# A change to a kernel

A Trainium2 kernel in raw Bass. Each change is traced through the code before it is run; then its result is given, and at the end why.

## The inputs

The reference program's inputs, by name, type and shape:

~~~text
x: float32 [12500, 64]
src: int32 [400000]
dst: int32 [400000]
edge_type_64: int32 [400000]
edge_weight1: float32 [400000, 1]
L0_gnn_W1: float32 [128, 64]
L0_gnn_b1: float32 [64]
L0_gnn_W2: float32 [64, 64]
L0_gnn_b2: float32 [64]
L0_gnn_Wg: float32 [64, 64]
L0_gnn_bg: float32 [64]
L1_gnn_W_attn: float32 [64, 128]
L1_gnn_b_attn: float32 [64]
L1_gnn_w_out: float32 [64]
L2_gnn_W1: float32 [64, 64]
L2_gnn_as1: float32 [64]
L2_gnn_ad1: float32 [64]
L2_gnn_b1: float32 [64]
L2_gnn_bn_gamma: float32 [64]
L2_gnn_bn_beta: float32 [64]
L2_gnn_bn_mean: float32 [64]
L2_gnn_bn_var: float32 [64]
L2_gnn_W2: float32 [64, 64]
L2_gnn_as2: float32 [64]
L2_gnn_ad2: float32 [64]
L2_gnn_b2: float32 [64]
L3_gnn_basis: float32 [64, 64, 64]
L3_gnn_comp: float32 [64, 64]
L3_gnn_bias: float32 [64]
L3_gnn_res_w: float32 [64, 64]
L3_gnn_res_b: float32 [64]
L3_gnn_gamma: float32 [64]
L3_gnn_beta: float32 [64]
~~~

## The kernel

This version passes the check below. Parts that the changes do not touch are left out, as marked.

~~~python
from contextlib import ExitStack, contextmanager
import concourse.bass as bass
from concourse import mybir
F32 = mybir.dt.float32
BF16 = mybir.dt.bfloat16
I32 = mybir.dt.int32
ALU = mybir.AluOpType
ACT = mybir.ActivationFunctionType
AX = mybir.AxisListType.X
P = 128
N = 12500
E = 400000
D = 64
R = 64
K = -(-N // P)
# ... lines 16 to 19 left out
RING = 3
# ... lines 21 to 30 left out
ROW = D + 2
PART = 16
PARTS = [(k, min(k + PART, K)) for k in range(0, K, PART)]
HALF = PART // 2
# ... lines 35 to 69 left out
def bc(ap, axis, shape):
    return ap.unsqueeze(axis).to_broadcast(shape)
def program(nc, x, src, dst, ety, ew, W, out):
# ... lines 73 to 93 left out
    with ctx:
        ctx.enter_context(nc.allow_non_contiguous_dma(reason="columns of one element per partition"))
        def sb(c, name, shape, dt=F32):
            return c.enter_context(nc.sbuf_tensor(name, shape, dt))
# ... lines 98 to 110 left out
        def pool_dma_sem(name):
            return ctx.enter_context(nc.semaphore(name))
# ... lines 113 to 119 left out
        nonempty = sb(ctx, "nonempty", [P, K])
# ... lines 121 to 127 left out
        real = sb(ctx, "real", [P, K])
        acc_landed = [pool_dma_sem(f"acc_landed{a}") for a in range(ACCS)]
        with phase() as c:
# ... lines 131 to 161 left out
            s_g1, s_g2, s_lq = (pool_dma_sem(n) for n in ("samples_gathered", "runs_gathered", "lastq_gathered"))
# ... lines 163 to 183 left out
            def _(act):
# ... lines 185 to 190 left out
                rest = N - 127 * K
                act.dma_start(xv[127:128, 0:rest * D],
                              x[127 * K:N, :].rearrange("(p k) f -> p (k f)", k=rest)).then_inc(s_x, 16)
# ... lines 194 to 252 left out
            def _(dve):
# ... lines 254 to 266 left out
                step(dve.tensor_scalar(real[:, :], nid[:, :], float(N), None, ALU.is_lt))
# ... lines 268 to 272 left out
                step(dve.tensor_tensor(cmp1, bc(frow[:, :], 1, [P, K, P]), bc(nid[:, :], 2, [P, K, P]), ALU.is_lt))
                step(dve.tensor_reduce(cnt[:, :], cmp1, AX, ALU.add))
# ... lines 275 to 278 left out
                step(dve.tensor_tensor(smps, smps, bc(nid[:, :], 2, [P, K, NSMP]), ALU.is_lt))
                step(dve.tensor_reduce(cnt[:, :], smps, AX, ALU.add))
# ... lines 281 to 292 left out
                step(dve.tensor_tensor(lt, lt, bc(nid[:, :], 2, [P, K, T]), ALU.is_lt))
                step(dve.tensor_reduce(cnt[:, :], lt, AX, ALU.add))
# ... lines 295 to 299 left out
                step(dve.tensor_tensor(nonempty[:, :], end[:, :], start[:, :], ALU.is_gt))
                step(dve.tensor_scalar(end[:, :], end[:, :], 1.0, 0.0, ALU.subtract, ALU.max))
                dve.tensor_copy(last_i[:, :], end[:, :]).then_inc(s_la, 1)
                step(dve.tensor_scalar(tmp[:, :], nonempty[:, :], -SKIP, SKIP, ALU.mult, ALU.add))
# ... lines 304 to 311 left out
        def projection(tag, c, h_in, w, bias, cols, tab, off):
# ... lines 313 to 343 left out
            def put(dve, step, g):
                k0, k1 = HALVES[g]
                dve.wait_ge(s_mm, g + 1)
                for n, k in enumerate(range(k0, k1, per_bank)):
                    m = min(per_bank, k1 - k)
                    ps = bank[2 + 2 * (g % 2) + n][:, 0:m * cols].rearrange("p (k f) -> p k f", k=m)
                    step(dve.tensor_tensor(tab[:, k:k + m, off:off + cols], ps, bc(bias, 1, [P, m, cols]), ALU.add))
            return turn, copy, multiply, put, s_o
        def halves(q):
            return [g for g, (k, _) in enumerate(HALVES) if PARTS[q][0] <= k < PARTS[q][1]]
        def node_block(tag, collect=None, load=None, update=None, act_update=None, norm=False, proj=None):
            with phase() as c:
                m = sb(c, f"{tag}_m", [P, K])
                sq = sb(c, f"{tag}_sq", [P, PART, D])
                s_all = [pool_dma_sem(f"{tag}_collected{q}") for q in range(len(PARTS))] if collect is not None else None
                s_x, s_cen, s_sq, s_var, s_std, s_tab = (sem(f"{tag}_{n}") for n in (
                    "updated", "centred", "squared", "var_done", "std_done", "table_stored"))
                if proj:
                    turn, copy, multiply, put, s_o = projection(tag, c, *proj["of"])
                    s_sc = pool_dma_sem(f"{tag}_scattered")
                block = c.enter_context(nc.Block())
                @block.gpsimd
                def _(pool):
                    if collect is not None:
                        for q, (k0, k1) in enumerate(PARTS):
                            for k in range(k0, k1):
                                pool.indirect_dma_start(
                                    out=collect[:, k, :], out_offset=None, in_=state_d,
                                    in_offset=bass.IndirectOffsetOnAxis(ap=last_i[:, k:k + 1], axis=0))\
                                    .then_inc(s_all[q], 16)
                    if proj:
                        target, source = proj["scatter"]
                        for g, (k0, k1) in enumerate(HALVES):
# ... lines 377 to 389 left out
                def _(sp):
# ... lines 391 to 399 left out
                    for q in range(len(PARTS) + 2):
                        if load and q < len(PARTS):
# ... lines 402 to 409 left out
                def _(pe):
                    if proj:
                        for q in range(len(PARTS)):
# ... lines 413 to 418 left out
                def _(act):
                    for q, (k0, k1) in enumerate(PARTS):
                        if act_update:
                            act_update(act, q, k0, k1)
                        if norm:
                            act.wait_ge(s_cen, q + 1)
                            act.activation(sq[:, 0:k1 - k0, :], x_sb[:, k0:k1, :], ACT.Square).then_inc(s_sq, 1)
# ... lines 426 to 431 left out
                def _(dve):
# ... lines 433 to 440 left out
                    for q, (k0, k1) in enumerate(PARTS):
                        xq, mq = x_sb[:, k0:k1, :], m[:, k0:k1]
                        wide = [P, k1 - k0, D]
                        if collect is not None:
                            dve.wait_ge(s_all[q], 16 * (k1 - k0))
                        if update:
                            update(dve, step, q, k0, k1)
                        if norm:
                            step(dve.tensor_reduce(mq, xq, AX, ALU.add))
                            step(dve.tensor_scalar(mq, mq, 1.0 / D, None, ALU.mult))
                            dve.tensor_tensor(xq, xq, bc(mq, 2, wide), ALU.subtract).then_inc(s_cen, 1)
# ... lines 452 to 454 left out
                            step(dve.tensor_reduce(mq, sq[:, 0:k1 - k0, :], AX, ALU.add))
# ... lines 456 to 458 left out
                            step(dve.tensor_tensor(xq, xq, bc(mq, 2, wide), ALU.mult))
# ... lines 460 to 462 left out
                    put_part(len(PARTS) - 1)
        def layernorm(dve, act, step, sq, m, s_var, s_std, part):
            if part == "act":
# ... lines 466 to 468 left out
            step(dve.tensor_reduce(m[:, :], x_sb[:, :, :], AX, ALU.add))
            step(dve.tensor_scalar(m[:, :], m[:, :], 1.0 / D, None, ALU.mult))
            step(dve.tensor_tensor(x_sb[:, :, :], x_sb[:, :, :], bc(m[:, :], 2, [P, K, D]), ALU.subtract))
            step(dve.tensor_tensor(sq, x_sb[:, :, :], x_sb[:, :, :], ALU.mult))
            step(dve.tensor_reduce(m[:, :], sq, AX, ALU.add))
# ... lines 474 to 476 left out
            step(dve.tensor_tensor(x_sb[:, :, :], x_sb[:, :, :], bc(m[:, :], 2, [P, K, D]), ALU.mult))
# ... lines 478 to 482 left out
        with phase() as c:
# ... lines 484 to 490 left out
            def _(sp):
# ... lines 492 to 498 left out
                sp.dma_start(bias_pair[:, D:2 * D], bc(W["L0_gnn_b1"], 0, [P, D])).then_inc(s_w, 16)
# ... lines 500 to 525 left out
        with phase() as c:
# ... lines 527 to 529 left out
            sums = [sb(c, f"sums{r}", [P, T, D + 1]) for r in range(RING)]
# ... lines 531 to 543 left out
            to = sb(c, "to", [P, T])
            s_idx = [sem(f"e0_idx{r}") for r in range(RING)]
            s_g = [pool_dma_sem(f"e0_gathered{r}") for r in range(RING)]
# ... lines 547 to 564 left out
            def _(pool):
# ... lines 566 to 569 left out
                def scatter(j, r, t):
                    hold(pool, acc_landed[t % ACCS], j * (16 * T // ACCS) + 16 * (1 + t // ACCS))
                    pool.indirect_dma_start(
                        out=acc_d[t % ACCS], out_offset=bass.IndirectOffsetOnAxis(ap=idxs[r][:, t:t + 1], axis=0),
                        in_=sums[r][:, t, :], in_offset=None, compute_op=ALU.add).then_inc(acc_landed[t % ACCS], 16)
# ... lines 575 to 594 left out
            def _(act):
# ... lines 596 to 602 left out
                def body(j, r, n):
# ... lines 604 to 606 left out
                    act.activation(keep[:, :, 1:T],
                                   bc(cont[:, bass.ds(j * T + 1, T - 1)], 1, [P, D, T - 1]), ACT.Copy).then_inc(s_bt, 1)
                    relu(j, 0)
                    for g, (t0, m) in enumerate(GROUPS):
# ... lines 611 to 620 left out
                        act.activation(sums[r][:, t0:t0 + m, :], psC, ACT.Copy).then_inc(s_Co, 1)
                chunk_loop(act, body)
            @block.tensor
            def _(pe):
# ... lines 625 to 634 left out
                def body(j, r, n):
                    hold(pe, s_H, j + (1 + RING))
                    turn(j, 0)
                    for g, (t0, m) in enumerate(GROUPS):
# ... lines 639 to 656 left out
            def _(dve):
# ... lines 658 to 666 left out
                def body(j, r, n):
# ... lines 668 to 680 left out
                    for g, (t0, m) in enumerate(GROUPS):
                        b = g % 2
                        dve.wait_ge(s_B, j * NG + (g + 1))
                        step(dve.tensor_tensor(same[b][:, 0:m, :],
                                               bank[2 + b][:, 0:m * P].rearrange("p (t q) -> p t q", t=m),
                                               bc(srcf[:, t0:t0 + m], 2, [P, m, P]), ALU.is_equal))
                        step(dve.tensor_tensor(earlier[:, 0:m, :], same[b][:, 0:m, :],
                                               bc(below[:, :], 1, [P, m, P]), ALU.mult))
                        dve.tensor_reduce(dup[:, t0:t0 + m], earlier[:, 0:m, :], AX, ALU.add)
# ... lines 690 to 705 left out
        def store_out():
            with phase() as c:
# ... lines 708 to 710 left out
                def _(sp):
# ... lines 712 to 715 left out
                    rest = N - 127 * K
                    sp.dma_start(out[127 * K:N, :].rearrange("(p k) f -> p (k f)", k=rest),
                                 xv[127:128, 0:rest * D]).then_inc(s_out, 16)
                    sp.wait_ge(s_out, 64)
        def segments(tag, kind, table, idx_src, head, wrow, fin):
            width = {"attn": ROW + D, "gat": ROW, "rel": D}[kind]
            chans = D if kind == "rel" else D + 1
            with phase() as c:
# ... lines 724 to 746 left out
                s_g = [pool_dma_sem(f"{tag}_gathered{r}") for r in range(RING)]
# ... lines 748 to 787 left out
                def _(act):
                    act.wait_ge(s_ini, 1)
                    def body(j, r, n):
                        if kind == "attn":
# ... lines 792 to 795 left out
                            act.activation(keep[:, :, 1:T],
                                           bc(cont[:, bass.ds(j * T + 1, T - 1)], 1, [P, D, T - 1]),
# ... lines 798 to 804 left out
                        act.activation(decay[:, :, 1:T],
                                       bc(wd[:, 0, 1:T], 1, [P, chans, T - 1]), ACT.Copy).then_inc(s_dc, 1)
# ... lines 807 to 820 left out
                def _(dve):
# ... lines 822 to 837 left out
                    def body(j, r, n):
# ... lines 839 to 848 left out
                        if kind == "attn":
# ... lines 850 to 852 left out
                            step(dve.tensor_tensor(H[:, :, :], H[:, :, :], bc(wrow[:, :], 1, [P, T, D]), ALU.mult))
                            step(dve.tensor_reduce(logit[:, :], H[:, :, :], AX, ALU.add))
# ... lines 855 to 876 left out
                        step(dve.tensor_tensor(V[:, :, :].rearrange("p f t -> p t f"), G[r][:, :, 0:chans],
                                               bc(weight, 2, [P, T, chans]), ALU.mult))
# ... lines 879 to 896 left out
        def hand_on(tag, fin):
            with phase() as c:
# ... lines 899 to 908 left out
                s_u, s_fix = (pool_dma_sem(f"{tag}_{n}") for n in ("last_rows", "fixed"))
# ... lines 910 to 937 left out
                def _(dve):
# ... lines 939 to 942 left out
                    step(dve.tensor_reduce(tops[:, 0:1], t1[:, :], AX, ALU.max))
# ... lines 944 to 958 left out
        with phase() as w:
# ... lines 960 to 965 left out
            with phase() as c:
# ... lines 967 to 969 left out
                def _(sp):
                    sp.dma_start(w_raw[:, :], W["L1_gnn_W_attn"]).then_inc(s_w, 16)
                    sp.dma_start(bias1[:, D:2 * D], bc(W["L1_gnn_b_attn"], 0, [P, D])).then_inc(s_w, 16)
                    sp.dma_start(wout[:, :], bc(W["L1_gnn_w_out"], 0, [P, D])).then_inc(s_w, 16)
# ... lines 974 to 983 left out
            with phase() as c:
                tab = sb(c, "tab1", [P, K, ROW + 2 * D])
                A = [sb(c, f"A{b}", [P, ACCS, PART, D + 1]) for b in range(2)]
                cnt = sb(c, "edges_of", [P, PART])
                s_acc = [sem(f"acc_loaded{b}") for b in range(2)]
                def load(sp, q):
                    k0, k1 = PARTS[q]
# ... lines 991 to 994 left out
                def update(dve, step, q, k0, k1):
# ... lines 996 to 1001 left out
                    step(dve.tensor_tensor(B[:, 0, 0:n, 0:D], B[:, 0, 0:n, 0:D], bc(cnt[:, 0:n], 2, [P, n, D]),
# ... lines 1003 to 1013 left out
        with phase() as w:
# ... lines 1015 to 1023 left out
            with phase() as c:
# ... lines 1025 to 1028 left out
                def _(sp):
                    for i in range(2):
                        sp.dma_start(w2c[i][:, :], W[f"L2_gnn_W{i + 1}"]).then_inc(s_w, 16)
                    for n, t in rowsw.items():
                        sp.dma_start(t[:, :], bc(W[f"L2_gnn_{n}"], 0, [P, D])).then_inc(s_w, 16)
# ... lines 1034 to 1049 left out
            def conv_tables(conv, h_in):
                tab, ad = tabs[conv - 1], ads[conv - 1]
                def extra(dve, step, k0, k1):
                    n = k1 - k0
                    step(dve.memset(tab[:, k0:k1, D], 1.0))
                    for name, dest in ((f"ad{conv}", ad[:, k0:k1]), (f"as{conv}", tab[:, k0:k1, D + 1])):
                        step(dve.tensor_tensor(prod[:, 0:n, :], tab[:, k0:k1, 0:D],
                                               bc(rowsw[name][:, :], 1, [P, n, D]), ALU.mult))
                        step(dve.tensor_reduce(dest, prod[:, 0:n, :], AX, ALU.add))
# ... lines 1059 to 1061 left out
            with phase() as c:
                S = sb(c, "S1", [P, K, ROW])
                z = sb(c, "z1", [P, PART, D])
                den = sb(c, "den1", [P, PART])
                def update(dve, step, q, k0, k1):
                    n, ne = k1 - k0, nonempty[:, k0:k1]
                    d = den[:, 0:n]
                    step(dve.tensor_tensor(d, S[:, k0:k1, D], ne, ALU.mult))
# ... lines 1070 to 1072 left out
                    step(dve.tensor_tensor(z[:, 0:n, :], S[:, k0:k1, 0:D], bc(d, 2, [P, n, D]), ALU.mult))
                    step(dve.tensor_tensor(x_sb[:, k0:k1, :], x_sb[:, k0:k1, :], z[:, 0:n, :], ALU.add))
                node_block("n1", collect=S, update=update, norm=True, proj=conv_tables(1, x_sb))
            for conv in (1, 2):
# ... lines 1077 to 1080 left out
                with phase() as c:
                    S = sb(c, f"{tg}_S", [P, K, ROW])
                    m = sb(c, f"{tg}_mx", [P, PART])
                    own = sb(c, f"{tg}_own", [P, PART])
                    top = sb(c, f"{tg}_topn", [P, PART])
                    ab = sb(c, f"{tg}_abn", [P, 2, PART])
                    z = sb(c, f"{tg}_z", [P, PART, D])
# ... lines 1088 to 1092 left out
                    def update(dve, step, q, k0, k1):
                        n, ne = k1 - k0, nonempty[:, k0:k1]
                        o, t, mm, a, b = own[:, 0:n], top[:, 0:n], m[:, 0:n], ab[:, 0, 0:n], ab[:, 1, 0:n]
                        wide, zz = [P, n, D], z[:, 0:n, :]
                        tq, Sq = tab[:, k0:k1, 0:D], S[:, k0:k1, 0:D]
# ... lines 1098 to 1100 left out
                        step(dve.tensor_tensor(t, S[:, k0:k1, D + 1], ne, ALU.mult))
# ... lines 1102 to 1107 left out
                        step(dve.tensor_tensor(mm, S[:, k0:k1, D], b, ALU.mult))
# ... lines 1109 to 1111 left out
                        step(dve.tensor_tensor(ab[:, :, 0:n], ab[:, :, 0:n], bc(mm, 1, [P, 2, n]), ALU.mult))
                        step(dve.tensor_tensor(zz, Sq, bc(b, 2, wide), ALU.mult))
                        step(dve.tensor_tensor(tq, tq, bc(a, 2, wide), ALU.mult))
                        step(dve.tensor_tensor(zz, zz, tq, ALU.add))
                        step(dve.tensor_tensor(zz, zz, bc(rowsw[f"b{conv}"][:, :], 1, wide), ALU.add))
                        if conv == 1:
                            hq = h_mid[:, k0:k1, :]
                            step(dve.scalar_tensor_tensor(hq, zz, 0.0, bc(rowsw["bn_gamma"][:, :], 1, wide),
                                                          ALU.max, ALU.mult))
                            step(dve.tensor_tensor(hq, hq, bc(rowsw["bn_beta"][:, :], 1, wide), ALU.add))
# ... lines 1122 to 1124 left out
                    node_block(f"{tg}n", collect=S, update=update, act_update=act_update, norm=(conv == 2),
                               proj=conv_tables(2, h_mid) if conv == 1 else None)
        with phase() as w:
# ... lines 1128 to 1132 left out
            rows3 = {n: sb(w, f"row_{n}", [P, D]) for n in ("bias", "res_b", "gamma", "beta")}
            fin3 = sb(w, "fin3", [P, ROW])
            NB = R * D // 512
            with phase() as c:
# ... lines 1137 to 1147 left out
                def _(sp):
# ... lines 1149 to 1151 left out
                    for n, t in rows3.items():
                        sp.dma_start(t[:, :], bc(W[f"L3_gnn_{n}"], 0, [P, D])).then_inc(s_w, 16)
# ... lines 1154 to 1191 left out
            with phase() as c:
# ... lines 1193 to 1213 left out
                def _(pool):
                    step = Steps(pool, sem("order_l3t"), apart=True)
                    def body(t, b, n):
                        if since(t, 1):
                            hold(pool, s_t, t)
                        high, middle, high2, low = (xc[:, :, i, :] for i in range(4))
                        all_left = left[:, :, :]
                        step.chunk(t, 5)
                        step(pool.tensor_copy(all_left, x_sb[:, bass.ds(t * 2, 2), :]))
                        step(pool.tensor_copy(high, all_left))
                        step(pool.tensor_tensor(all_left, all_left, high, ALU.subtract))
                        pool.tensor_copy(high2, high)
                        step(pool.tensor_copy(middle, all_left))
                        step(pool.tensor_tensor(all_left, all_left, middle, ALU.subtract))
                        pool.tensor_copy(low, all_left).then_inc(s_cut, 1)
                    trips(pool, body)
                @block.tensor
                def _(pe):
                    def turn(t):
                        hold(pe, s_cut, t + 1)
                        for i in range(4):
                            ins = pe.transpose(turned_x[i // 2][:, i % 2 * P:(i % 2 + 1) * P],
                                               xc[:, i // 2, 2 * (i % 2):2 * (i % 2) + 2, :], identb[:, :])
                        ins.then_inc(s_t, 1)
                    def body(t, b, n):
                        hold(pe, s_lo, t + 1)
                        hold(pe, s_hi, t + 1)
                        for m in range(2 * NB):
                            h, q, e = m // NB, m % NB, m % 2
                            if m == 4 and not (isinstance(t, int) and t == TRIPS - 1):
                                turn(t + 1)
                            if m >= 4 or since(t, 1):
                                hold(pe, s_ev[e], t * NB + (m // 2 - 1))
                            for i, (xpart, wpart) in enumerate(((0, w_hh), (0, w_mm), (1, w_lh))):
                                ins = pe.matmul(bank[1 + m % 4][:, :],
                                                lhsT=xT[b][:, (2 * h + xpart) * P:(2 * h + xpart + 1) * P],
                                                rhs=wpart[:, q * 512:(q + 1) * 512], start=(i == 0), stop=(i == 2))
                            ins.then_inc(s_mm[e], 1)
                    turn(0)
                    trips(pe, body)
                def copies(eng, e, t, b, n, turned, copy):
                    for m in range(e, 2 * NB, 2):
                        h, q = m // NB, m % NB
                        if q == e and since(t, 2):
                            hold(eng, s_y[2 * b + h], n * 16)
                        eng.wait_ge(s_mm[e], t * NB + (m // 2 + 1))
                        copy(yb[2 * b + h][:, q * 512:(q + 1) * 512], bank[1 + m % 4][:, :]).then_inc(s_ev[e], 1)
                        if m // 2 == 3 and not (isinstance(t, int) and t == TRIPS - 1):
                            turned(t + 1, 1 - b)
                @block.scalar
                def _(act):
                    def turned(t, b):
                        act.wait_ge(s_t, t + 1)
                        act.activation(xT[b][:, 0:2 * P], turned_x[0], ACT.Copy).then_inc(s_lo, 1)
                    turned(0, 0)
                    trips(act, lambda t, b, n: copies(act, 0, t, b, n, turned,
                                                   lambda o, a: act.activation(o, a, ACT.Copy)))
                @block.vector
                def _(dve):
                    def turned(t, b):
                        dve.wait_ge(s_t, t + 1)
                        dve.tensor_copy(xT[b][:, 2 * P:4 * P], turned_x[1]).then_inc(s_hi, 1)
                    turned(0, 0)
                    trips(dve, lambda t, b, n: copies(dve, 1, t, b, n, turned, lambda o, a: dve.tensor_copy(o, a)))
                @block.sync
                def _(sp):
                    def body(t, b, n):
                        for h in range(2):
                            for e in range(2):
                                sp.wait_ge(s_ev[e], t * NB + NB // 2 * (h + 1))
                            sp.dma_start(y_v[:, bass.ds(t * (2 * R * D) + h * R * D, R * D)], yb[2 * b + h][:, :])\
                                .then_inc(s_y[2 * b + h], 16)
                    trips(sp, body)
                    for b in range(4):
                        sp.wait_ge(s_y[b], 16 * len(range(b // 2, TRIPS, 2)))
            segments("e3", "rel", y_d, idx3_d, None, None, fin3)
            hand_on("f3", fin3)
            with phase() as c:
                S = sb(c, "S3", [P, K, ROW])
                res = sb(c, "res3", [P, K, D])
# ... lines 1294 to 1301 stand in the diff
                block = c.enter_context(nc.Block())
                @block.gpsimd
                def _(pool):
# ... lines 1305 to 1312 stand in the diff
                    for g in range(len(HALVES)):
                        if g + 1 < len(HALVES):
                            turn(pe, g + 1)
                        multiply(pe, g)
                    for v in range(2):
                        pe.wait_ge(s_p, v + 1)
                        pe.matmul(bank[v][:, 0:D], lhsT=ones[:, :], rhs=part[:, :], start=True, stop=True)\
                            .then_inc(s_tot, 1)
                @block.scalar
                def _(act):
                    for g in range(len(HALVES)):
                        copy(act, g)
                    act.wait_ge(s_bv, 1)
                    act.activation(mean[:, :], mean[:, :], ACT.Sqrt).then_inc(s_bs, 1)
                    layernorm(None, act, None, None, m, s_var, s_std, "act")
                @block.vector
                def _(dve):
                    step = Steps(dve, sem("order_n3"))
# ... lines 1331 to 1349 stand in the diff
                    dve.tensor_scalar(mean[:, :], bank[1][:, 0:D], 1.0 / N, BN_EPS, ALU.mult, ALU.add).then_inc(s_bv, 1)
                    dve.wait_ge(s_bs, 1)
                    step(dve.reciprocal(mean[:, :], mean[:, :]))
                    step(dve.tensor_tensor(mean[:, :], mean[:, :], rows3["gamma"][:, :], ALU.mult))
                    step(dve.tensor_tensor(y, y, bc(mean[:, :], 1, [P, K, D]), ALU.mult))
                    step(dve.tensor_tensor(y, y, bc(rows3["beta"][:, :], 1, [P, K, D]), ALU.add))
                    step(dve.tensor_tensor(x_sb[:, :, :], x_sb[:, :, :], y, ALU.add))
                    layernorm(dve, None, step, y, m, s_var, s_std, "dve")
        store_out()
_INS = ["x", "src", "dst", "edge_type_64", "edge_weight1"]
_WEIGHTS = ["L0_gnn_W1", "L0_gnn_b1", "L0_gnn_W2", "L0_gnn_b2", "L0_gnn_Wg", "L0_gnn_bg",
            "L1_gnn_W_attn", "L1_gnn_b_attn", "L1_gnn_w_out",
            "L2_gnn_W1", "L2_gnn_as1", "L2_gnn_ad1", "L2_gnn_b1", "L2_gnn_bn_gamma", "L2_gnn_bn_beta",
            "L2_gnn_bn_mean", "L2_gnn_bn_var", "L2_gnn_W2", "L2_gnn_as2", "L2_gnn_ad2", "L2_gnn_b2",
            "L3_gnn_basis", "L3_gnn_comp", "L3_gnn_bias", "L3_gnn_res_w", "L3_gnn_res_b",
            "L3_gnn_gamma", "L3_gnn_beta"]
def kernel(**inputs):
    import numpy as _np
    import concourse.bacc as _bacc
    from concourse import mybir as _mybir
    from concourse.bass_utils import run_bass_kernel_spmd as _run
    nc = _bacc.Bacc("TRN2", target_bir_lowering=False, num_devices=1)
    arrays, aps = {}, {}
    for name in _INS + _WEIGHTS:
        a = _np.ascontiguousarray(inputs[name])
        arrays[f"in_{name}"] = a
        aps[name] = nc.dram_tensor(f"in_{name}", a.shape, _mybir.dt.from_np(a.dtype), kind="ExternalInput").ap()
    out = nc.dram_tensor("out_0", (N, D), F32, kind="ExternalOutput").ap()
    program(nc, *(aps[n] for n in _INS), {n: aps[n] for n in _WEIGHTS}, out)
    r = _run(nc, [arrays], core_ids=[0])
    return r.results[0]["out_0"]
~~~

## The check

Each version is built for the chip and then run in the instruction-level simulator with its race detector on. The run must end, and the outputs must be finite and agree with the reference within bounds. A version can fail by a data race, a semaphore race, a deadlock, NaN or inf, wrong values, a read of memory that it has not written, or a refusal by the build. The simulator fills memory that was never written with NaN and refuses most reads of bytes that still belong to an earlier tile.

## Change 1, to the kernel above

~~~diff
--- before.py
+++ after.py
@@ -1294,8 +1294,9 @@
                 sq = sb(c, "sq3", [P, K, D])
                 m = sb(c, "m3", [P, K])
                 part = sb(c, "part3", [P, D])
+                sums = sb(c, "sums3", [P, len(PARTS), D])
                 mean = sb(c, "mean3", [P, D])
-                s_all = pool_dma_sem("f3_collected")
+                s_all = [pool_dma_sem(f"f3_collected{q}") for q in range(len(PARTS))]
                 turn, copy, multiply, put, s_o = projection("l3p", c, x_sb, w_res[:, :], rows3["res_b"][:, :], D, res, 0)
                 s_var, s_std, s_p, s_tot, s_bv, s_bs = (sem(f"n3_{n}") for n in (
                     "var", "std", "partial", "total", "batch_var", "batch_std"))
@@ -1305,8 +1306,9 @@
                     for k in range(K):
                         pool.indirect_dma_start(out=S[:, k, :], out_offset=None, in_=state_d,
                                                 in_offset=bass.IndirectOffsetOnAxis(ap=last_i[:, k:k + 1], axis=0))\
-                            .then_inc(s_all, 16)
-                    pool.wait_ge(s_all, 16 * K)
+                            .then_inc(s_all[k // PART], 16)
+                    for q, (k0, k1) in enumerate(PARTS):
+                        pool.wait_ge(s_all[q], 16 * (k1 - k0))
                 @block.tensor
                 def _(pe):
                     turn(pe, 0)
@@ -1331,19 +1333,25 @@
                     for g in range(len(HALVES)):
                         put(dve, step, g)
                         dve.sem_inc(s_o, 1)
-                    dve.wait_ge(s_all, 16 * K)
                     y = sq[:, :, :]
+                    pad = N - (P - 1) * K
                     over_nodes = lambda ap: ap.rearrange("p k f -> p f k")
-                    step(dve.tensor_tensor(y, S[:, :, 0:D], bc(nonempty[:, :], 2, [P, K, D]), ALU.mult))
-                    step(dve.tensor_tensor(y, y, bc(rows3["bias"][:, :], 1, [P, K, D]), ALU.add))
-                    step(dve.tensor_scalar(y, y, 0.0, None, ALU.max))
-                    step(dve.scalar_tensor_tensor(y, res[:, :, :], 0.0, y, ALU.max, ALU.add))
-                    step(dve.tensor_tensor(y, y, bc(real[:, :], 2, [P, K, D]), ALU.mult))
-                    dve.tensor_reduce(part[:, :], over_nodes(y), AX, ALU.add).then_inc(s_p, 1)
+                    for q, (k0, k1) in enumerate(PARTS):
+                        yq, wide = sq[:, k0:k1, :], [P, k1 - k0, D]
+                        dve.wait_ge(s_all[q], 16 * (k1 - k0))
+                        step(dve.tensor_tensor(yq, S[:, k0:k1, 0:D], bc(nonempty[:, k0:k1], 2, wide), ALU.mult))
+                        step(dve.tensor_tensor(yq, yq, bc(rows3["bias"][:, :], 1, wide), ALU.add))
+                        step(dve.tensor_scalar(yq, yq, 0.0, None, ALU.max))
+                        step(dve.scalar_tensor_tensor(yq, res[:, k0:k1, :], 0.0, yq, ALU.max, ALU.add))
+                        if k1 > pad:
+                            step(dve.tensor_tensor(yq, yq, bc(real[:, k0:k1], 2, wide), ALU.mult))
+                        step(dve.tensor_reduce(sums[:, q, :], over_nodes(yq), AX, ALU.add))
+                    dve.tensor_reduce(part[:, :], over_nodes(sums[:, :, :]), AX, ALU.add).then_inc(s_p, 1)
                     dve.wait_ge(s_tot, 1)
                     step(dve.tensor_scalar(mean[:, :], bank[0][:, 0:D], 1.0 / N, None, ALU.mult))
                     step(dve.tensor_tensor(y, y, bc(mean[:, :], 1, [P, K, D]), ALU.subtract))
-                    step(dve.tensor_tensor(y, y, bc(real[:, :], 2, [P, K, D]), ALU.mult))
+                    step(dve.tensor_tensor(sq[:, pad:K, :], sq[:, pad:K, :],
+                                           bc(real[:, pad:K], 2, [P, K - pad, D]), ALU.mult))
                     step(dve.tensor_tensor(res[:, :, :], y, y, ALU.mult))
                     dve.tensor_reduce(part[:, :], over_nodes(res[:, :, :]), AX, ALU.add).then_inc(s_p, 1)
                     dve.wait_ge(s_tot, 2)
~~~

### Trace

1. The hunks in order.
 - Allocation: adds `sums3`, [P, len(PARTS), D] in F32, and turns `s_all` from one semaphore into a list, one per entry of PARTS.
 - Pool: each gather increments `s_all[k // PART]`, and the single closing wait becomes one wait per part.
 - Vector, first pass: the single wait and the whole-width operations become a loop over PARTS on slices of S, sq, res, nonempty and real. The mask is applied only where `k1 > pad`. Each part is reduced to `sums[:, q, :]`, and then sums is reduced to `part`.
 - Vector, second pass: the mask after the mean is subtracted covers only columns pad to K.

2. Constants. K = ceil(12500/128) = 98, since 97*128 = 12416 and 98*128 = 12544. PARTS is (0,16), (16,32), (32,48), (48,64), (64,80), (80,96), (96,98), which is seven entries. pad = 12500 - 127*98 = 12500 - 12446 = 54. `sums3` is [128, 7, 64], or 1792 bytes per partition.

3. Names. Does `sums3` collide with the earlier `sums{r}`? That loop runs `for r in range(RING)` with RING = 3, so its names end at sums2, and that tensor belongs to an earlier phase. `f3_collected0` to `f3_collected6` differ from `f"{tag}_collected{q}"` for the printed node_block tag n1. The other printed tags are formed as `f"{tg}n"`, which end in n, so they cannot equal f3. `hand_on("f3", ...)` makes f3_last_rows and f3_fixed. No printed name is doubled.

4. Space. The growth is 1792 bytes beside S (98*66*4 = 25872), res (25088) and sq (25088). The whole total includes unprinted tensors and cannot be formed. Six more semaphores are taken for the life of `ctx`, because `pool_dma_sem` enters them there. The Trainium skill gives 256 semaphores per NeuronCore. The printed persistent ones are a few dozen, among them seven for each collecting node block, three per segments call, two per hand_on. How `sem` recycles its own semaphores is left out, so the full count stays open; nothing printed shows exhaustion.

5. Pool increments. k = 0 to 15 go to index 0, k = 48 to 63 to index 3, and k = 96 and 97 to 97 // 16 = 6, the last index. The totals are 256 for indices 0 to 5 and 32 for index 6. The waits ask for `16 * (k1 - k0)`: 256 for a full part and 32 for the last. Each wait equals the sum of all increments that its semaphore receives.

6. Can a wait be met by the wrong increments? Several gathers in flight share a semaphore, and the Trainium skill warns that a threshold below the total can be filled by parts of later DMAs. Here no later gather adds to index q beyond its own part, so 256 is reached only when all sixteen have posted all sixteen increments. The last index likewise needs both of its gathers. The increments come only from Pool's DMAs, and no clear of these semaphores is printed. The threshold is exact.

7. Which columns does each Vector wait cover? For q = 0 the wait precedes `S[:, k0:k1, 0:D]` with columns 0 to 15, the columns counted on index 0. For q = 3 it is columns 48 to 63, and for q = 6 it is 96 and 97. Gathers into later columns may still be landing while Vector reads part q, but they write `S[:, k, :]` for k outside k0:k1, so the bytes are disjoint. By q = 6 Vector has observed every part, and Pool also waits for all of them before the block ends. The removed wait of 16*K is therefore replaced on both engines.

8. Is anything read before its wait? `res` is written by `put` through `step(...)` for every g, ahead of the loop and on the same engine. The removed wait named only the gathers and ordered nothing about res. nonempty and real date from the setup phase. Nothing else loses an order.

9. Same-engine dependencies. The Trainium skill says a Vector read after a Vector write needs a semaphore wait. Every operation in the loop, including the reduction into `sums[:, q, :]`, is inside `step`. The body of Steps is left out. The old text used the same form: a stepped mask of y and then a bare `dve.tensor_reduce(part...)` reading y. The new bare reduction directly follows the stepped `sums[:, 6, :]`, and the earlier six writes are older steps in the same chain. The new wait between parts only delays issue.

10. Shapes and operands. `wide` is [128, 16, 64] for a full part and [128, 2, 64] for the last; nonempty's slice is expanded to the same shape. `over_nodes(yq)` gives [128, 64, 16] or [128, 64, 2], and reducing X yields [128, 64], which matches `sums[:, q, :]`. The final input is [128, 64, 7], giving [128, 64] for `part`. All operands are F32 in SBUF starting at partition 0, so no two inputs start in different quadrants. In-place operations keep identical input and output patterns, so there is no partial overlap.

11. Is all of `sums` written before it is read? q runs 0 to 6 and writes each of the seven rows with all 64 channels; the reduction reads exactly these. The loop also writes sq columns 0 to 97 completely, so the later whole-width `y` read has no unwritten column.

12. Does skipping the mask change values? The loads put x rows from 127*K on into partition 127 and limit them to `rest = N - 127 * K`, so nodes are laid out p*98 + k. The line defining nid is left out, but real is `nid < N`, and this layout makes real zero only on partition 127 with k at least 54. Parts 0, 1 and 2 end at 48 and hold no padding. For q = 3, 64 > 54, so columns 48 to 63 are masked, and parts 4 to 6 follow. No padded column escapes.

13. Second pass. After subtracting the mean, padded entries hold -mean. The mask over 54:98 has width 44 and shape [128, 44, 64], and it zeroes just those entries. Columns 0 to 53 would have been multiplied by one. The variance sum therefore sees the same terms as before. The `y` alias still exists for `res`, the scale and shift, and layernorm.

14. Numerics and the matmul handshake. The sum of 98 terms is regrouped into seven partial sums, a rounding-level difference in F32. `part` is written and raises s_p to 1, PE reads it, and Vector waits for s_tot at 1 before the second write of part. The count of s_p increments remains two, matching PE's two waits.

15. Deadlock. Pool issues all 98 gathers before any of its new waits, and the gathers wait on nothing from Vector. Vector's part waits can always be reached, so no cycle appears.

16. Weighing. The riskiest new access is Vector's read of S for part q while later gathers are in flight. It is closed by `dve.wait_ge(s_all[q], 16 * (k1 - k0))`, whose threshold is that semaphore's complete total. The mask boundary of 54 also closes. What remains is the unprinted budget of memory and semaphores. The forecast is that the version passes.

Verdict before the run: it passes the check (chance of passing: 92 in 100).

### Result

The version passed the check.

## Why change 1 passed

A near version failed with a semaphore race:

~~~text
SemaphoreRace: DVE (I-18333) waits for semaphore $119 f3_collected >= 256, which can be met by Pool (I-17741) (incremented it to 16), Pool (I-17744) (incremented it to 32), Pool (I-17747) (incremented it to 48), Pool (I-17750) (incremented it to 64), Pool (I-17753) (incremented it to 80), Pool (I-17756) (incremented it to 96), Pool (I-17759) (incremented it to 112), Pool (I-17762) (incremented it to 128), Pool (I-17765) (incremented it to 144), Pool (I-17768) (incremented it to 160), Pool (I-17771) (incremented it to 176), Pool (I-17774) (incremented it to 192), Pool (I-17777) (incremented it to 208), Pool (I-17780) (incremented it to 224), Pool (I-17783) (incremented it to 240), Pool (I-177 [cut]
~~~

From that version to this one:

~~~diff
--- before.py
+++ after.py
@@ -1297,5 +1297,5 @@
                 sums = sb(c, "sums3", [P, len(PARTS), D])
                 mean = sb(c, "mean3", [P, D])
-                s_all = pool_dma_sem("f3_collected")
+                s_all = [pool_dma_sem(f"f3_collected{q}") for q in range(len(PARTS))]
                 turn, copy, multiply, put, s_o = projection("l3p", c, x_sb, w_res[:, :], rows3["res_b"][:, :], D, res, 0)
                 s_var, s_std, s_p, s_tot, s_bv, s_bs = (sem(f"n3_{n}") for n in (
@@ -1307,6 +1307,7 @@
                         pool.indirect_dma_start(out=S[:, k, :], out_offset=None, in_=state_d,
                                                 in_offset=bass.IndirectOffsetOnAxis(ap=last_i[:, k:k + 1], axis=0))\
-                            .then_inc(s_all, 16)
-                    pool.wait_ge(s_all, 16 * K)
+                            .then_inc(s_all[k // PART], 16)
+                    for q, (k0, k1) in enumerate(PARTS):
+                        pool.wait_ge(s_all[q], 16 * (k1 - k0))
                 @block.tensor
                 def _(pe):
@@ -1338,5 +1339,5 @@
                     for q, (k0, k1) in enumerate(PARTS):
                         yq, wide = sq[:, k0:k1, :], [P, k1 - k0, D]
-                        dve.wait_ge(s_all, 16 * k1)
+                        dve.wait_ge(s_all[q], 16 * (k1 - k0))
                         step(dve.tensor_tensor(yq, S[:, k0:k1, 0:D], bc(nonempty[:, k0:k1], 2, wide), ALU.mult))
                         step(dve.tensor_tensor(yq, yq, bc(rows3["bias"][:, :], 1, wide), ALU.add))
~~~

The easiest place to break is Vector reading part q of S while later gathers are still in flight. The deciding rule comes from the Trainium skill's page on DMA: engines finish independently, so when DMAs in flight together share a semaphore, a threshold below their total can be filled by early completions of later ones.

The line `.then_inc(s_all[k // PART], 16)` keeps it right. Each semaphore receives only its own part's increments: 16 gathers × 16 = 256 for six parts, and 2 × 16 = 32 for columns 96 and 97. `dve.wait_ge(s_all[q], 16 * (k1 - k0))` asks for exactly that total, so it is met only when every gather of the part has landed.

The near version kept one `f3_collected` and waited with `16 * k1`. The message names Vector's wait for `>= 256`, the first part's threshold, against a final total of 98 × 16 = 1568. It lists the Pool gathers that can meet the wait; the list is cut, so whether it goes past the sixteenth gather is not printed. That later gathers are among them is likely, since they increment the same semaphore and nothing printed orders them after the wait or after the increments it counts.

The passing kernel before the change also used one semaphore, but waited only for `16 * K`, the full total, which protected it. The near version on a chip: not run.

The trace in hindsight. The forecast was right. Step 6 decided it: it named the partial-threshold hazard and closed it with the exact per-part totals; step 5 supplied the counts 256 and 32. The pass settles, for the build and the simulator, step 4's open space and semaphore budget and step 9's unseen body of Steps. Step 3's account of the node_block tags covers only the printed calls, because the call that uses the printed `load` and its `update` is not shown. Step 12 rested on the left-out line that defines nid and on the row layout.

To carry over. When one wait for a group of DMAs is split into waits for parts of it, check that each part has its own semaphore, or that later increments are ordered after the wait or after the increments it counts, and that each threshold equals all the increments that semaphore receives by then; without that order, a partial threshold on a shared one does not show which DMA landed.
